# Start-up synchronisation between constant building and the scalar engine in a hand-scheduled conditional-weights kernel (split-float32 GEMM, sorted steps, five engines)

A Trainium2 kernel in raw Bass, reviewed for correctness before it was run.

## The reference

~~~python
import numpy as np
import jax
import jax.numpy as jnp
def _softmax(x, axis=-1):
    return jax.nn.softmax(x, axis=axis)
def _gelu(x):
    return jax.nn.gelu(x, approximate=True)
def _silu(x):
    return jax.nn.silu(x)
def _sigmoid(x):
    return jax.nn.sigmoid(x)
def _layernorm(x, axis=-1, eps=1e-05):
    m = jnp.mean(x, axis=axis, keepdims=True)
    v = jnp.var(x, axis=axis, keepdims=True)
    return (x - m) / jnp.sqrt(v + eps)
def _scatter_add(tgt, idx, src, axis=0):
    return tgt.at[idx].add(src)
def _segment_sum(src, seg, n):
    return jax.ops.segment_sum(src, seg, n)
kernel_name = 'mk_cond_resid_d2_seqx_r2_6278c0'
def setup_inputs(seed: int=0):
    np.random.seed(seed)
    _w = jnp.asarray
    def _rec_inputs():
        import jax
        import jax.numpy as jnp
        _rk = jax.random.key(seed)
        x = -7.109e-05 + 0.9999 * jax.random.normal(jax.random.fold_in(_rk, 1), (32, 128, 2048), jnp.float32)
        _lenS = 128 - jax.random.randint(jax.random.fold_in(_rk, 7), (32,), 0, max(1, 128 // 4) + 1, jnp.int32)
        _lenS2 = 128 - jax.random.randint(jax.random.fold_in(_rk, 8), (32,), 0, max(1, 128 // 4) + 1, jnp.int32)
        itok_B_0_15 = jax.random.randint(jax.random.fold_in(_rk, 11), (32,), 0, 16, jnp.int32)
        itok_B_3_7 = jax.random.randint(jax.random.fold_in(_rk, 12), (32,), 3, 8, jnp.int32)
        return (x, itok_B_0_15, itok_B_3_7)
    x, itok_B_0_15, itok_B_3_7 = _rec_inputs()
    def _L0_cond_setup():
        import jax, jax.numpy as jnp
        import numpy as np
        B, C, T = (64, 128, 2048)
        S, D = (16, 128)
        key = jax.random.key(seed)
        k1, k2, k3 = jax.random.split(key, 3)
        x = jax.random.normal(k1, (B, C, T), dtype=jnp.float32)
        condition = jax.random.randint(k2, (B,), 0, S, dtype=jnp.int64)
        bound = float(np.sqrt(6.0 / C))
        weights = jax.random.uniform(k3, (S, C, D), dtype=jnp.float32, minval=-bound, maxval=bound)
        return {'x': x, 'condition': condition, 'weights': weights}
    _L0_cond_all = _L0_cond_setup()
    _L0_cond_in = {k: v for k, v in _L0_cond_all.items() if k in ('weights',)}
    del _L0_cond_all
    def _L1_cond_setup():
        import jax, jax.numpy as jnp
        import numpy as np
        MAX_LORAS, OUT, IN = (8, 2048, 2048)
        B, S = (4, 1024)
        key = jax.random.key(seed)
        k1, k2, k3 = jax.random.split(key, 3)
        x = jax.random.normal(k1, (B, S, IN), dtype=jnp.float32)
        weight = jax.random.normal(k2, (MAX_LORAS, OUT, IN), dtype=jnp.float32) * 0.02
        adapter_ids = jax.random.randint(k3, (B,), 0, MAX_LORAS, dtype=jnp.int32)
        return {'x': x, 'weight': weight, 'adapter_ids': adapter_ids}
    _L1_cond_all = _L1_cond_setup()
    _L1_cond_in = {k: v for k, v in _L1_cond_all.items() if k in ('weight',)}
    del _L1_cond_all
    return {'x': x, 'itok_B_0_15': itok_B_0_15, 'itok_B_3_7': itok_B_3_7, 'L0_cond_weights': _L0_cond_in['weights'], 'L1_cond_weight': _L1_cond_in['weight']}
def reference(x, itok_B_0_15, itok_B_3_7, L0_cond_weights, L1_cond_weight):
    import jax
    import jax.numpy as jnp
    def _L0_cond_ref(x, condition, weights):
        import jax, jax.numpy as jnp
        import numpy as np
        B, C, T = (64, 128, 2048)
        S, D = (16, 128)
        W = weights[condition]
        return jnp.einsum('bct,bcd->bdt', x, W)
    def _L1_cond_ref(x, weight, adapter_ids):
        import jax, jax.numpy as jnp
        import numpy as np
        MAX_LORAS, OUT, IN = (8, 2048, 2048)
        B, S = (4, 1024)
        w = weight[adapter_ids]
        return jnp.einsum('bsi,boi->bso', x, w)
    x = x + _L0_cond_ref(x, itok_B_0_15, L0_cond_weights)
    x = x + _L1_cond_ref(x, L1_cond_weight, itok_B_3_7)
    return x
_drawn_inputs = setup_inputs
def setup_inputs(seed=0):
    import zlib
    import numpy as np
    out = dict(_drawn_inputs(seed))
    spreads = {}
    factors = {}
    for name, (base, spread) in spreads.items():
        noise = np.random.default_rng([zlib.crc32(name.encode()), seed]).standard_normal(out[name].shape)
        drawn = base * np.exp(spread * noise) if base else spread * noise
        out[name] = jnp.asarray(drawn.astype(out[name].dtype))
    for name, factor in factors.items():
        out[name] = (out[name] * factor).astype(out[name].dtype)
    return out
~~~

## The kernel before

This version failed with a data race:

~~~text
RaceCondition: Single-core race (core 0)
WRITE(ident) without proper synchronization with prior op READ(ident) which is Activation instruction #1, but this WRITE is only synchronized with Activation instructions through #0.
Prior Instruction I-348 : ACT Activation wait:S[consts_made]>=1 out=[dt.float32@out_sb0_set:[[512, 128], [1, 1]]] in=[dt.float32@ident_set:[[128, 128], [1, 1]], 0, 1, 0] func=ActivationFunctionType.Copy 
Current Instruction I-279 :  PL TensorScalarAffineSelect out=[dt.float32@ident_set:[[128, 128], [1, 128]]] in=[R[Pool_val_1065353216_280], dt.float32@ident_set:[[128, 128], [1, 128]]] base=0 pattern=[[-1, 128]] channel_multiplier=1 compare_op=AluOpType.not_equal fill_value=nan  update:S[consts_made]++1
~~~

~~~python
from contextlib import ExitStack
import concourse.bass as bass
from concourse import mybir
F32 = mybir.dt.float32
F32R = mybir.dt.float32r
I32 = mybir.dt.int32
ALU = mybir.AluOpType
COPY = mybir.ActivationFunctionType.Copy
AX_X = mybir.AxisListType.X
ds = bass.ds
P = 128
B = 32
T = 2048
NC = 512
CHUNKS = T // NC
STEPS = CHUNKS * B
KB = T // P
SQ = 32
QUAD = P // SQ
PIECES = 4
KP = KB // PIECES
PF = SQ * KP
XF = T // QUAD
OA = NC // SQ
WBUF = KB * NC
HALF = KP * NC // 2
MAXQ = 32
DMA = 16
def build(nc, x, cond, adapter, w0, w1, out):
    ctx = ExitStack()
    with ctx:
        def sb(name, shape, dt=F32):
            return ctx.enter_context(nc.sbuf_tensor(name, shape, dt))
        def ps(name, shape):
            return ctx.enter_context(nc.psum_tensor(name, shape, F32))
        def sem(name):
            return ctx.enter_context(nc.semaphore(name))
        w_high = sb("w_high", [P, 2 * WBUF], F32R)
        w_low = sb("w_low", [P, 2 * WBUF], F32R)
        w_nat = [sb(f"w_nat{s}", [P, OA * PF]) for s in range(2)]
        w_turn = sb("w_turn", [P, KP * NC])
        x_nat = sb("x_nat", [P, QUAD * XF])
        x_turn = sb("x_turn", [P, KB * P])
        x_high = [sb(f"x_high{s}", [P, KB * P], F32R) for s in range(2)]
        x_low = [sb(f"x_low{s}", [P, KB * P], F32R) for s in range(2)]
        z_raw = sb("z_raw", [P, NC])
        z_high = sb("z_high", [P, NC], F32R)
        z_low = sb("z_low", [P, NC], F32R)
        a_full = sb("a_full", [P, P])
        a_high = sb("a_high", [P, P], F32R)
        a_low = sb("a_low", [P, P], F32R)
        out_sb = [sb(f"out_sb{s}", [P, NC]) for s in range(2)]
        ident = sb("ident", [P, P])
        chunk_seq, counting, key_row, not_before, at_step, own, before, before_group, hot = (
            x_turn[:, i * P:(i + 1) * P] for i in range(9))
        by_group = hot[:, 0:2 * MAXQ]
        part_i = sb("part_i", [P, 1], I32)
        seq_i = sb("seq_i", [P, 1], I32)
        quad_i = sb("quad_i", [P, 1], I32)
        ids_row = sb("ids_row", [P, B], I32)
        cond_i = sb("cond_i", [B, 1], I32)
        cols = sb("cols", [P, 15])
        COLS = ["seq", "cond", "result", "group", "first_row", "first_eye", "one",
                "quad", "key", "group_key", "rank", "start", "first", "row", "next_group"]
        def col(first, last=None):
            return cols[:, COLS.index(first):COLS.index(last or first) + 1]
        SEQ, COND, RESULT, GROUP = range(4)
        step_tab = sb("step_tab", [4, STEPS + 2], I32)
        buffer_tab = sb("buffer_tab", [4, STEPS + 2], I32)
        ROW, EYE, FIRST = range(3)
        group_tab = sb("group_tab", [3, 2 * MAXQ + 2], I32)
        z_ps = [ps(f"z_ps{s}", [P, NC]) for s in range(2)]
        out_ps = ps("out_ps", [P, NC])
        group_ps, group_tab_ps, step_ps = z_ps[1][:, 0:1], z_ps[1][0:3, P:P + 2 * MAXQ], z_ps[0][0:4, 0:STEPS]
        ids_loaded = sem("ids_loaded")
        consts_made = sem("consts_made")
        sort_step = sem("sort_step")
        sort_mm = sem("sort_mm")
        group_tables = sem("group_tables")
        step_tables = sem("step_tables")
        w_loaded = [sem(f"w_loaded{s}") for s in range(2)]
        w_diag = sem("w_diag")
        w_half_turned = sem("w_half_turned")
        w_turned = sem("w_turned")
        w_rounded = sem("w_rounded")
        w_ready = sem("w_ready")
        x_loaded = sem("x_loaded")
        x_turned = sem("x_turned")
        x_high_made = sem("x_high_made")
        x_split = sem("x_split")
        a_loaded = sem("a_loaded")
        a_ready = sem("a_ready")
        a_high_made = sem("a_high_made")
        a_split = sem("a_split")
        gemm_done = sem("gemm_done")
        z_copied = sem("z_copied")
        z_split = sem("z_split")
        out_made = sem("out_made")
        out_copied = sem("out_copied")
        out_stored = [sem(f"out_stored{s}") for s in range(2)]
        block = ctx.enter_context(nc.Block())
        def by_step(eng, row, t, most, tab=step_tab):
            return eng.value_load(tab[row:row + 1, ds(t, 1)], min_val=0, max_val=most)
        def of_group(eng, row, q, most):
            return eng.value_load(group_tab[row:row + 1, ds(q, 1)], min_val=0, max_val=most)
        def count_groups(eng):
            return by_step(eng, GROUP, STEPS - 1, MAXQ - 1) + 1
        @block.sync
        def _(sp):
            sp.dma_start(ids_row[:], adapter.partition_broadcast(P)).then_inc(ids_loaded, DMA)
            sp.dma_start(cond_i[:], cond.rearrange("(b o) -> b o", o=1)).then_inc(ids_loaded, DMA)
            sp.wait_ge(group_tables, 1)
            rows = w1.rearrange("e o i -> (e o) i")
            def load_group(q):
                row = of_group(sp, ROW, q, rows.shape[0] - NC)
                chunk = rows[ds(row, NC), :].rearrange("(a p) i -> p a i", p=SQ)
                for m in range(PIECES):
                    s = m % 2
                    sp.wait_ge(w_turned, q * PIECES + m + 1)
                    for b in range(QUAD):
                        i0 = b * (T // QUAD) + m * PF
                        sp.dma_start(w_nat[s][b * SQ:(b + 1) * SQ, :].rearrange("p (a f) -> p a f", f=PF),
                                     chunk[:, :, i0:i0 + PF]).then_inc(w_loaded[s], DMA)
            load_group(0)
            sp.wait_ge(step_tables, 1)
            with sp.Fori(1, count_groups(sp)) as q:
                load_group(q)
        @block.gpsimd
        def _(pool):
            nc.gpsimd.memset(ident[:], 0.0).then_inc(consts_made, 1)
            nc.gpsimd.iota(chunk_seq.rearrange("p (c b) -> p c b", b=B), [[256, CHUNKS], [1, B]], channel_multiplier=0,
                           allow_small_or_imprecise_dtypes=True).then_inc(consts_made, 1)
            nc.gpsimd.iota(counting, [[1, P]], channel_multiplier=0,
                           allow_small_or_imprecise_dtypes=True).then_inc(consts_made, 1)
            nc.gpsimd.iota(part_i[:], [[0, 1]], channel_multiplier=1).then_inc(consts_made, 1)
            pool.wait_ge(consts_made, 1)
            nc.gpsimd.affine_select(out=ident[:], in_=ident[:], compare_op=ALU.not_equal, fill=1.0, base=0,
                                    pattern=[[-1, P]], channel_multiplier=1).then_inc(consts_made, 1)
            pool.wait_ge(consts_made, 5)
            def x_rest(t, s):
                pool.wait_ge(x_high_made, t + 1)
                nc.gpsimd.tensor_tensor(x_low[s][:], x_turn[:], x_high[s][:], ALU.subtract).then_inc(x_split, 1)
            def z_rest(t):
                pool.wait_ge(z_copied, 2 * t + 2)
                nc.gpsimd.tensor_tensor(z_low[:], z_raw[:], z_high[:], ALU.subtract).then_inc(z_split, 1)
            def a_parts(t):
                pool.wait_ge(a_loaded, (t + 1) * DMA)
                nc.gpsimd.tensor_tensor(a_full[:], a_full[:], ident[:], ALU.add).then_inc(a_ready, 1)
                pool.wait_ge(a_high_made, t + 1)
                nc.gpsimd.tensor_tensor(a_low[:], a_full[:], a_high[:], ALU.subtract).then_inc(a_split, 1)
            x_rest(0, 0)
            x_rest(1, 1)
            a_parts(0)
            with pool.Fori(0, STEPS // 2 - 1) as p:
                for s in (1, 0):
                    t = 2 * p + (2 - s)
                    z_rest(t - 1)
                    x_rest(t + 1, 1 - s)
                    a_parts(t)
            z_rest(STEPS - 2)
            a_parts(STEPS - 1)
            z_rest(STEPS - 1)
        @block.scalar
        def _(act):
            act.sem_inc(out_copied, 1)
            def load_x(t):
                b = by_step(act, SEQ, t, B - 1)
                for j in range(QUAD):
                    act.dma_start(x_nat[j * SQ:(j + 1) * SQ, :].rearrange("p (a f) -> p a f", a=QUAD),
                                  x[ds(b, 1), :, j * XF:(j + 1) * XF].rearrange("o (a p) f -> p (o a) f", p=SQ))\
                        .then_inc(x_loaded, DMA)
            def load_a(t):
                c = by_step(act, COND, t, w0.shape[0] - 1)
                act.dma_start(a_full[:], w0[ds(c, 1), :, :].rearrange("o c d -> (o c) d")).then_inc(a_loaded, DMA)
            def take_x(t, s):
                act.wait_ge(x_turned, t + 1)
                nc.scalar.activation(x_high[s][:], x_turn[:], COPY).then_inc(x_high_made, 1)
            def take_z(t, s):
                act.wait_ge(gemm_done, t + 2)
                nc.scalar.activation(z_raw[:], z_ps[s][:], COPY).then_inc(z_copied, 1)
                nc.scalar.activation(z_high[:], z_ps[s][:], COPY).then_inc(z_copied, 1)
            def take_out(t, s, stored):
                at = by_step(act, RESULT, t, B * P * T - NC)
                if stored is not None:
                    act.wait_ge(out_stored[s], stored * DMA)
                act.wait_ge(out_made, t + 1)
                nc.scalar.activation(out_sb[s][:], out_ps[:], COPY).then_inc(out_copied, 1)
                act.wait_ge(out_copied, t + 2)
                act.dma_start(bass.AP(out.tensor, at, [[T, P], [1, NC]]), out_sb[s][:]).then_inc(out_stored[s], DMA)
            def take_a(t):
                act.wait_ge(a_ready, t + 1)
                nc.scalar.activation(a_high[:], a_full[:], COPY).then_inc(a_high_made, 1)
            def beside(t, s, stored, more=True):
                take_z(t - 1, 1 - s)
                act.wait_ge(a_split, t)
                load_a(t)
                if more:
                    take_x(t + 1, 1 - s)
                    load_x(t + 2)
                take_out(t - 1, 1 - s, stored)
                take_a(t)
            act.wait_ge(consts_made, 1)
            nc.scalar.activation(out_sb[0][:, 0:1], ident[:, 0:1], COPY)
            act.wait_ge(step_tables, 1)
            load_x(0)
            load_a(0)
            take_x(0, 0)
            load_x(1)
            for m in range(PIECES):
                for h in range(2):
                    if h == 0:
                        act.wait_ge(w_half_turned, m + 1)
                    else:
                        act.wait_ge(w_turned, m + 3)
                    at = m * KP * NC + h * HALF
                    nc.scalar.activation(w_high[:, at:at + HALF], w_turn[:, h * HALF:(h + 1) * HALF], COPY)\
                        .then_inc(w_rounded, 1)
            take_x(1, 1)
            load_x(2)
            take_a(0)
            beside(1, 1, None)
            beside(2, 0, None)
            with act.Fori(1, STEPS // 2 - 1) as p:
                beside(2 * p + 1, 1, p)
                beside(2 * p + 2, 0, p)
            beside(STEPS - 1, 1, STEPS // 2 - 1, more=False)
            take_z(STEPS - 1, 1)
            take_out(STEPS - 1, 1, STEPS // 2 - 1)
            for s in range(2):
                act.wait_ge(out_stored[s], STEPS // 2 * DMA)
        @block.vector
        def _(dve):
            done = [0]
            def link(instruction):
                done[0] += 1
                instruction.then_inc(sort_step, 1)
                dve.wait_ge(sort_step, done[0])
            dve.sem_inc(w_turned, 2)
            nc.vector.memset(cols[:], 0.0).then_inc(sort_step, 1)
            nc.vector.memset(step_tab[:], 0).then_inc(sort_step, 1)
            done[0] = 2
            dve.wait_ge(consts_made, 5)
            nc.vector.tensor_scalar(seq_i[:], part_i[:], B - 1, None, ALU.bitwise_and).then_inc(sort_step, 1)
            nc.vector.tensor_scalar(quad_i[:], part_i[:], P - B, None, ALU.bitwise_and).then_inc(sort_step, 1)
            done[0] += 2
            dve.wait_ge(sort_step, done[0])
            nc.vector.tensor_copy(col("seq"), seq_i[:]).then_inc(sort_step, 1)
            nc.vector.tensor_copy(col("quad"), quad_i[:]).then_inc(sort_step, 1)
            nc.vector.tensor_scalar(col("result"), quad_i[:], float(NC // B), None, ALU.mult).then_inc(sort_step, 1)
            nc.vector.memset(col("one"), 1.0).then_inc(sort_step, 1)
            done[0] += 4
            dve.wait_ge(sort_step, done[0])
            link(nc.vector.scalar_tensor_tensor(out=col("result"), in0=col("seq"), scalar=float(P * T),
                                                in1=col("result"), op0=ALU.mult, op1=ALU.add))
            dve.wait_ge(ids_loaded, 2 * DMA)
            link(nc.vector.scalar_tensor_tensor(
                out=key_row.rearrange("p (c b) -> p c b", b=B),
                in0=ids_row[:].unsqueeze(1).to_broadcast([P, CHUNKS, B]), scalar=float(B),
                in1=chunk_seq.rearrange("p (c b) -> p c b", b=B), op0=ALU.mult, op1=ALU.add))
            link(nc.vector.tensor_tensor(own, key_row, ident[:], ALU.mult))
            link(nc.vector.reduce_sum(col("key"), own, AX_X))
            nc.vector.tensor_scalar(before, key_row, col("key"), None, ALU.is_lt).then_inc(sort_step, 1)
            nc.vector.tensor_tensor(col("group_key"), col("key"), col("seq"), ALU.subtract).then_inc(sort_step, 1)
            nc.vector.tensor_scalar(not_before, key_row, col("key"), None, ALU.is_ge).then_inc(sort_step, 1)
            done[0] += 3
            dve.wait_ge(sort_step, done[0])
            nc.vector.tensor_scalar(before_group, key_row, col("group_key"), None, ALU.is_lt).then_inc(sort_step, 1)
            nc.vector.reduce_sum(col("rank"), before, AX_X).then_inc(sort_step, 1)
            done[0] += 2
            dve.wait_ge(sort_step, done[0])
            link(nc.vector.reduce_sum(col("start"), before_group, AX_X))
            link(nc.vector.tensor_tensor(col("first"), col("rank"), col("start"), ALU.is_equal))
            assert done[0] == RANKED
            nc.vector.tensor_scalar(at_step, counting, col("rank"), None, ALU.is_equal).then_inc(sort_step, 1)
            nc.vector.tensor_copy(col("cond")[0:B, :], cond_i[:]).then_inc(sort_step, 1)
            nc.vector.tensor_scalar(col("row"), col("quad"), -float(T // B * 256 // B - NC // B), None,
                                    ALU.mult).then_inc(sort_step, 1)
            nc.vector.tensor_tensor(col("first_eye"), col("quad"), col("first"), ALU.mult).then_inc(sort_step, 1)
            done[0] += 4
            dve.wait_ge(sort_step, done[0])
            link(nc.vector.scalar_tensor_tensor(out=col("row"), in0=col("group_key"), scalar=float(T // B),
                                                in1=col("row"), op0=ALU.mult, op1=ALU.add))
            nc.vector.tensor_tensor(col("first_row"), col("row"), col("first"), ALU.mult).then_inc(sort_step, 1)
            dve.wait_ge(sort_mm, 1)
            nc.vector.tensor_scalar(col("group"), group_ps, -1.0, None, ALU.add).then_inc(sort_step, 1)
            nc.vector.tensor_copy(col("next_group"), group_ps).then_inc(sort_step, 1)
            done[0] += 3
            dve.wait_ge(sort_step, done[0])
            nc.vector.tensor_scalar(by_group[:, 0:MAXQ], counting[:, 0:MAXQ], col("group"), None,
                                    ALU.is_equal).then_inc(sort_step, 1)
            nc.vector.tensor_scalar(by_group[:, MAXQ:], counting[:, 0:MAXQ], col("next_group"), None,
                                    ALU.is_ge).then_inc(sort_step, 1)
            done[0] += 2
            assert done[0] == GROUPED
            dve.wait_ge(sort_mm, 2)
            nc.vector.tensor_copy(group_tab[:, 0:2 * MAXQ], group_tab_ps).then_inc(group_tables, 1)
            dve.wait_ge(sort_mm, 3)
            link(nc.vector.tensor_copy(step_tab[:, 0:STEPS], step_ps))
            nc.vector.tensor_scalar(buffer_tab[:], step_tab[:], 1, WBUF.bit_length() - 1, ALU.bitwise_and,
                                    ALU.logical_shift_left).then_inc(step_tables, 1)
            def add_identity(n, m, eye):
                squares = bass.AP(w_nat[m % 2], m * KP * PF, [[OA * PF, P], [PF + SQ, KP], [1, SQ]])
                one = ident[:, ds(eye, SQ)].unsqueeze(1).to_broadcast([P, KP, SQ])
                nc.vector.tensor_tensor(squares, squares, one, ALU.add).then_inc(w_diag, 1)
                dve.wait_ge(w_diag, n + 1)
            def turn(m, r0, r1):
                nat = w_nat[m % 2][:].rearrange("p (a r c) -> p r a c", r=KP, c=SQ)
                turned = w_turn[:].rearrange("p (r a c) -> p r a c", r=KP, c=SQ)
                return nc.vector.transpose(turned[:, r0:r1], nat[:, r0:r1])
            def turn_x(t):
                dve.wait_ge(x_loaded, t * (QUAD * DMA) + QUAD * DMA)
                if not (isinstance(t, int) and t == 0):
                    dve.wait_ge(x_split, t)
                nc.vector.transpose(x_turn[:].rearrange("p (k a c) -> p k a c", a=QUAD, c=SQ),
                                    x_nat[:].rearrange("p (a k c) -> p k a c", a=QUAD, c=SQ))\
                    .then_inc(x_turned, 1)
            eye = of_group(dve, EYE, 0, P - SQ)
            turn_x(0)
            for m in range(PIECES):
                dve.wait_ge(w_loaded[m % 2], (m // 2 + 1) * (QUAD * DMA))
                add_identity(m, m, eye)
                turn(m, 0, KP // 2).then_inc(w_half_turned, 1)
                turn(m, KP // 2, KP).then_inc(w_turned, 1)
                for h in range(2):
                    at = m * KP * NC + h * HALF
                    dve.wait_ge(w_rounded, 2 * m + h + 1)
                    last = nc.vector.tensor_tensor(w_low[:, at:at + HALF], w_turn[:, h * HALF:(h + 1) * HALF],
                                                   w_high[:, at:at + HALF], ALU.subtract)
                last.then_inc(w_ready, 1)
                dve.wait_ge(w_ready, m + 1)
            turn_x(1)
            def prepare(q, buf, eye, pieces):
                for m in pieces:
                    n = q * PIECES + m
                    at = buf * WBUF + m * KP * NC
                    high = w_high[:, at:at + KP * NC]
                    low = w_low[:, at:at + KP * NC]
                    dve.wait_ge(w_loaded[m % 2], (q * 2 + m // 2 + 1) * (QUAD * DMA))
                    add_identity(n, m, eye)
                    turn(m, 0, KP).then_inc(w_turned, 1)
                    dve.wait_ge(w_turned, n + 3)
                    nc.vector.tensor_copy(high, w_turn[:]).then_inc(w_rounded, 1)
                    dve.wait_ge(w_rounded, n + PIECES + 1)
                    nc.vector.tensor_tensor(low, w_turn[:], high, ALU.subtract).then_inc(w_ready, 1)
                    dve.wait_ge(w_ready, n + 1)
            def turn_ahead(start, end):
                with dve.If(end > start):
                    with dve.Fori(start, end) as t:
                        turn_x(t + 2)
            def beside(q, buf, first=False):
                eye = of_group(dve, EYE, q + 1, P - SQ)
                start = of_group(dve, FIRST, q + MAXQ, STEPS - 1)
                if not first:
                    dve.wait_ge(gemm_done, start + 1)
                prepare(q + 1, buf, eye, range(0, PIECES // 2))
                turn_x(start + 2)
                prepare(q + 1, buf, eye, range(PIECES // 2, PIECES))
                turn_ahead(start + 1, of_group(dve, FIRST, q + (MAXQ + 1), STEPS - 1))
            beside(0, 1, first=True)
            with dve.Fori(1, count_groups(dve) - 1, 2) as q:
                beside(q, 0)
                beside(q + 1, 1)
            last_start = of_group(dve, FIRST, count_groups(dve) + (MAXQ - 1), STEPS - 1)
            turn_ahead(last_start, STEPS - 1)
        @block.tensor
        def _(pe):
            pe.sem_inc(gemm_done, 1)
            pe.wait_ge(sort_step, RANKED)
            nc.tensor.matmul(group_ps, not_before, col("first"), start=True, stop=True).then_inc(sort_mm, 1)
            pe.wait_ge(sort_step, GROUPED)
            nc.tensor.matmul(group_tab_ps, col("first_row", "one"), by_group, start=True, stop=True).then_inc(sort_mm, 1)
            nc.tensor.matmul(step_ps, col("seq", "group"), at_step, start=True, stop=True).then_inc(sort_mm, 1)
            pe.wait_ge(step_tables, 1)
            def high_passes(t, s):
                q = by_step(pe, GROUP, t, MAXQ - 1)
                at = by_step(pe, GROUP, t, WBUF, buffer_tab)
                pe.wait_ge(x_high_made, t + 1)
                for k in range(KB):
                    if k % KP == 0:
                        pe.wait_ge(w_ready, q * PIECES + (k // KP + 1))
                    xs = x_high[s][:, k * P:(k + 1) * P]
                    nc.tensor.matmul(z_ps[s][:], xs, w_high[:, ds(at + k * NC, NC)], start=(k == 0), stop=False)
                    nc.tensor.matmul(z_ps[s][:], xs, w_low[:, ds(at + k * NC, NC)], start=False, stop=False)
                return at
            def low_pass(t, s, at):
                pe.wait_ge(x_split, t + 1)
                for k in range(KB):
                    xs = x_low[s][:, k * P:(k + 1) * P]
                    last = nc.tensor.matmul(z_ps[s][:], xs, w_high[:, ds(at + k * NC, NC)],
                                            start=False, stop=(k == KB - 1))
                last.then_inc(gemm_done, 1)
            def by_a(t):
                pe.wait_ge(z_split, t + 1)
                pe.wait_ge(a_split, t + 1)
                pe.wait_ge(out_copied, t + 1)
                nc.tensor.matmul(out_ps[:], a_high[:], z_high[:], start=True, stop=False)
                nc.tensor.matmul(out_ps[:], a_high[:], z_low[:], start=False, stop=False)
                nc.tensor.matmul(out_ps[:], a_low[:], z_high[:], start=False, stop=True).then_inc(out_made, 1)
            def step(t, s):
                at = high_passes(t, s)
                by_a(t - 1)
                low_pass(t, s, at)
            low_pass(0, 0, high_passes(0, 0))
            with nc.Fori(0, STEPS // 2 - 1, engines=(mybir.EngineType.PE,), hint_back_edge=True) as p:
                step(2 * p + 1, 1)
                step(2 * p + 2, 0)
            step(STEPS - 1, 1)
            by_a(STEPS - 1)
RANKED = 19
GROUPED = 29
_INS = ["x", "itok_B_0_15", "itok_B_3_7", "L0_cond_weights", "L1_cond_weight"]
def kernel(**inputs):
    import numpy as np
    import concourse.bacc as bacc
    from concourse.bass_utils import run_bass_kernel_spmd
    nc = bacc.Bacc("TRN2", target_bir_lowering=False, num_devices=1, dynamic_dma_scratch_size=1024)
    arrays, args = {}, []
    for name in _INS:
        a = np.ascontiguousarray(inputs[name])
        arrays[f"in_{name}"] = a
        args.append(nc.dram_tensor(f"in_{name}", a.shape, mybir.dt.from_np(a.dtype), kind="ExternalInput").ap())
    args.append(nc.dram_tensor("out", (B, P, T), F32, kind="ExternalOutput").ap())
    build(nc, *args)
    r = run_bass_kernel_spmd(nc, [arrays], core_ids=[0])
    return r.results[0]["out"]
~~~

## The change

The kernel folds both residual layers into `out = (I + W0)^T · x · (I + W1^T)`. It sorts the 128 (chunk, batch) steps by adapter, so that each 512-row block of `w1` is loaded, transposed and split into high and low parts once per group. Five engines run a software pipeline ordered by hand-written semaphores. This revision makes the scalar engine's early warm-up activation wait until all five constant-building instructions of GpSimd are complete, so that its read of `ident` follows the last write.

~~~diff
--- before.py
+++ after.py
@@ -198,9 +198,9 @@
                     take_x(t + 1, 1 - s)
                     load_x(t + 2)
                 take_out(t - 1, 1 - s, stored)
                 take_a(t)
-            act.wait_ge(consts_made, 1)
+            act.wait_ge(consts_made, 5)
             nc.scalar.activation(out_sb[0][:, 0:1], ident[:, 0:1], COPY)
             act.wait_ge(step_tables, 1)
             load_x(0)
             load_a(0)
~~~

## The check

The check is the build for the chip, then a run in the instruction-level simulator with its race detector on. The run must end, and the outputs must be finite and agree with the reference within bounds. The ways it can end:

A. it passes
B. a data race: two accesses to the same memory (SBUF, PSUM or DRAM) that nothing orders, a PSUM bank conflict among them
C. a semaphore race: a wait that different increments can meet, or an increment or clear that is not ordered with a wait and can change what the wait sees
D. deadlock or hang: instructions wait on each other for ever, whether the build finds the cycle, the simulator stops, or the run times out
E. NaN or inf turns up in an output or on the way
F. wrong values: finite, but they differ from the reference by more than the check allows
G. a read of memory that was never written or still holds another tile's data, or an access out of bounds
H. the build refuses the kernel: no space, an operand or instruction that the hardware rules do not allow, or a check of the builder such as low-precision accumulation
I. the chip stops the program with an error

## The review, before the run

**The edited wait.** Pool increments `consts_made` five times: `memset`, three `iota`s and `affine_select`. It waits on no other engine before the fifth. `act.wait_ge(consts_made, 5)` therefore orders the warm-up read of `ident` after its last write and cannot deadlock. Nothing writes `ident` afterwards. The warm-up write to `out_sb[0][:, 0:1]` carries no increment, but later ACT increments cover it before `take_out(0, 0, None)`. The reported race is closed.

**Buffers, found safe.**
- `x_turn` scratch: `turn_x(0)` follows `dve.wait_ge(sort_mm, 3)`, so PE has read `not_before`, `by_group` and `at_step`. Later turns wait `x_split >= t`.
- `x_high`/`x_low`: rewritten only after `take_z(t - 1)` has seen `gemm_done >= t + 1`.
- `z_raw`, `z_high`, `z_low`, `a_high`, `a_low`: rewritten after `out_made >= t`, directly or through `z_copied` and `a_high_made`.
- `a_full`: reloaded after `a_split >= t`.
- `z_ps[s]`: `by_a(t-2)` waits `z_split`, which follows both ACT reads. The sort's use of these banks ends before `step_tables`.
- `out_ps`: guarded by `out_copied >= t + 1`, seeded with 1.
- `w_high`/`w_low`: `gemm_done >= start + 1` means the previous group's last step is finished.
- `w_nat`: `w_turned` starts at 2, so piece n waits for the turn of piece n-2.

**Counts.** `RANKED` = 19 and `GROUPED` = 29 match the DVE increments. ACT adds 8 to `w_rounded`, and group 1 then waits for 9. Each output slot gets 64 stores, matching the final wait. `load_x(128)` reads a zero table column and is consumed by `turn_x(128)`. The paired DVE loop needs an even group count. Every chunk has the same adapters, so the count is a multiple of four.

**Layout.** The w and x transposes both place `i = b*512 + k*32 + c` on partition `b*32 + c`. `add_identity` hits `i == o` through `eye = 32*chunk`. `row` gives `2048*id + 512*chunk`. `result` stays below 2^23, so it is exact in fp32. High/low splitting keeps the numerics tight.

**Least trust: the condition column.** Partition p stands for chunk `p >> 5`, batch `p & 31`. `seq`, `result` and `group` are filled on all 128 partitions. The condition is loaded only into `cond_i = sb("cond_i", [B, 1], I32)` and copied by `nc.vector.tensor_copy(col("cond")[0:B, :], cond_i[:])`. Partitions 32 to 127 keep the zero of `memset(cols[:], 0.0)`.

The step table is `matmul(step_ps, col("seq", "group"), at_step)`, and `at_step[p, t]` is one only where `rank[p] == t`. The key is `256*chunk + 32*id + b`, so the chunk dominates and partitions 32 to 127 own ranks 32 to 127. Row `COND` is therefore correct for t = 0..31 and zero for t = 32..127.

`load_a(t)` uses `by_step(act, COND, t, ...)` with no reduction of t modulo 32. From step 32 on it loads `w0[0]` for every batch. No other line writes that row or replicates the column.

Every batch whose condition is not 0 thus gets the wrong `W0` in output columns 512 to 2047. `W0` entries are uniform within ±0.217, and contracting 128 of them with z (std about 1.35) gives a term of std about 1.9. The wrong matrix changes most of three quarters of the output by order 2. Index 0 is in range and initialised, so nothing raises an error; the values are finite and wrong.

The earlier run stopped at a start-up instruction, so it says nothing about this path. No race or hang turned up that would stop the run before the comparison.

Chances: A 5%, B 5%, C 2%, D 2%, E 1%, F 82%, G 1%, H 1%, I 1%.

Forecast: F.

## The result

The version gave wrong values.

~~~text
output 0 (32, 128, 2048): relative error 9.706e-01 (under 2e-2 is asked for); farthest at (21, 97, 1352): -9.383745193481445 for 5.232168674468994
~~~

## The repair

A later version passed the same check. Against the failing version:

~~~diff
--- before.py
+++ after.py
@@ -58,7 +58,7 @@
         seq_i = sb("seq_i", [P, 1], I32)
         quad_i = sb("quad_i", [P, 1], I32)
         ids_row = sb("ids_row", [P, B], I32)
-        cond_i = sb("cond_i", [B, 1], I32)
+        cond_i = sb("cond_i", [P, 1], I32)
         cols = sb("cols", [P, 15])
         COLS = ["seq", "cond", "result", "group", "first_row", "first_eye", "one",
                 "quad", "key", "group_key", "rank", "start", "first", "row", "next_group"]
@@ -108,7 +108,7 @@
         @block.sync
         def _(sp):
             sp.dma_start(ids_row[:], adapter.partition_broadcast(P)).then_inc(ids_loaded, DMA)
-            sp.dma_start(cond_i[:], cond.rearrange("(b o) -> b o", o=1)).then_inc(ids_loaded, DMA)
+            sp.dma_start(cond_i[:], bass.AP(cond.tensor, 0, [[0, CHUNKS], [1, B], [1, 1]])).then_inc(ids_loaded, DMA)
             sp.wait_ge(group_tables, 1)
             rows = w1.rearrange("e o i -> (e o) i")
             def load_group(q):
@@ -272,7 +272,7 @@
             link(nc.vector.tensor_tensor(col("first"), col("rank"), col("start"), ALU.is_equal))
             assert done[0] == RANKED
             nc.vector.tensor_scalar(at_step, counting, col("rank"), None, ALU.is_equal).then_inc(sort_step, 1)
-            nc.vector.tensor_copy(col("cond")[0:B, :], cond_i[:]).then_inc(sort_step, 1)
+            nc.vector.tensor_copy(col("cond"), cond_i[:]).then_inc(sort_step, 1)
             nc.vector.tensor_scalar(col("row"), col("quad"), -float(T // B * 256 // B - NC // B), None,
                                     ALU.mult).then_inc(sort_step, 1)
             nc.vector.tensor_tensor(col("first_eye"), col("quad"), col("first"), ALU.mult).then_inc(sort_step, 1)
~~~

## Which parts matter

Each of these was run through the same check:

- only the part of the repair at lines 61 to 61 (from `cond_i = sb("cond_i", [B, 1], I32)`) of the failing version: was refused by the build ("AssertionError: in_.size() = 32, out.size() = 128 in_.shape = (32, 1), out.shape = (128, 1) /   line 423, in kernel: build(nc, *args) /   line 108, in build: @block.sync")
- only the part of the repair at lines 111 to 111 (from `sp.dma_start(cond_i[:], cond.rearrange("(b o) -> b o", o=1)).then_inc(`) of the failing version: was refused by the build ("AssertionError: in_.size() = 128, out.size() = 32 in_.shape = (4, 32, 1), out.shape = (32, 1) /   line 423, in kernel: build(nc, *args) /   line 108, in build: @block.sync")
- only the part of the repair at lines 275 to 275 (from `nc.vector.tensor_copy(col("cond")[0:B, :], cond_i[:]).then_inc(sort_st`) of the failing version: was refused by the build ("AssertionError: tensor_copy partition size mismatch: AP[0] has 128 partitions, AP[1] has 32 partitions /   line 423, in kernel: build(nc, *args) /   line 231, in build: @block.vector")
- the repair without its part at lines 61 to 61 (from `cond_i = sb("cond_i", [B, 1], I32)`) of the failing version: was refused by the build ("AssertionError: in_.size() = 128, out.size() = 32 in_.shape = (4, 32, 1), out.shape = (32, 1) /   line 423, in kernel: build(nc, *args) /   line 108, in build: @block.sync")
- the repair without its part at lines 111 to 111 (from `sp.dma_start(cond_i[:], cond.rearrange("(b o) -> b o", o=1)).then_inc(`) of the failing version: was refused by the build ("AssertionError: in_.size() = 32, out.size() = 128 in_.shape = (32, 1), out.shape = (128, 1) /   line 423, in kernel: build(nc, *args) /   line 108, in build: @block.sync")
- the repair without its part at lines 275 to 275 (from `nc.vector.tensor_copy(col("cond")[0:B, :], cond_i[:]).then_inc(sort_st`) of the failing version: was refused by the build ("AssertionError: tensor_copy partition size mismatch: AP[0] has 32 partitions, AP[1] has 128 partitions /   line 423, in kernel: build(nc, *args) /   line 231, in build: @block.vector")

## Why

**The fault.** The step tables are built from one row per partition. Partition p stands for chunk `p >> 5` and batch `p & 31`. This shows in the masks `B - 1` for `seq_i` and `P - B` for `quad_i`, both applied to all 128 partitions of `part_i`. The columns `seq`, `result` and `group` are filled on all 128 partitions.

The condition is not. Its buffer is `cond_i = sb("cond_i", [B, 1], I32)`, its load brings 32 values, and `nc.vector.tensor_copy(col("cond")[0:B, :], cond_i[:])` writes partitions 0 to 31 only. Partitions 32 to 127 keep the zero from `nc.vector.memset(cols[:], 0.0)`.

**How it reaches the output.** `matmul(step_ps, col("seq", "group"), at_step)` picks, for each step t, the partition whose rank is t. The key is `256*chunk + 32*id + b`. Here `32*id + b` is at most 32·7 + 31 = 255, so the chunk dominates the order. Ranks 0 to 31 therefore come from partitions 0 to 31, and ranks 32 to 127 from partitions 32 to 127.

Row `COND` of `step_tab` is thus right for 32 steps and zero for the other 96. `load_a(t)` uses it directly, so chunks 1 to 3 (output columns 512 to 2047) are computed with `w0[0]`. Only batches whose condition really is 0 escape.

**Fit with the message.** Index 0 is in bounds and initialised, so no earlier check objects. The farthest element, (21, 97, 1352), lies in columns 1024 to 1535, which is chunk 2.

The size fits as well, by an estimate that was not run.
- Entries of `W0` have variance 2/128, so `W0` adds twice z's variance and the output has three times it.
- Putting one random `W0` in place of another gives an error of four times z's variance.
- If about 15/16 of the batches have a nonzero condition, the relative norm error is √(4/3 · 3/4 · 15/16) ≈ 0.97, against 9.706e-01 reported.
- The page does not define the metric or list the conditions, so this is support and not proof.

**The repair.** `cond_i` becomes `[P, 1]`. The DMA reads the 32 ids four times through `[[0, CHUNKS], [1, B], [1, 1]]`, so partition 32·c + b receives the condition of batch b. The copy then fills the whole column. This is a cure: `COND` becomes right for every step, and the version passes.

The three lines form one change. Each alone, and the repair without any one of them, was refused by the build for a size or partition mismatch. Those runs show only that shapes tie the lines together; none of them reached a comparison of values.

**What has no part in it.** The edit under review, `act.wait_ge(consts_made, 5)`, is not among the repaired lines and stays as it was. The earlier version already had the condition lines as they stand here, but its run stopped at the `ident` race before any output was compared.

**Not settled.** No run printed `step_tab` or the error per chunk, so correctness of columns 0 to 511 in the failing run is inferred from the code.

## On a chip

A chip would give the same kind of wrong values, silently: the table row is computed as zero and `w0[0]` is a legal address, so this fault would not stop the program. This rests on the kernel's code; no run on a chip is shown.

## The review in hindsight

The forecast and the cause were both right. The deciding step was to compare the partition extent of every column fed to the step-table matmul: "The condition is loaded only into `cond_i = sb("cond_i", [B, 1], I32)`", beside the columns filled on 128 partitions. The second step was to show from the key that partitions 32 to 127 own ranks 32 to 127, which made the missing values reach real steps.

It also looked for two escapes, a reduction of t modulo 32 in `load_a` and another line that writes the row or replicates the column, and found neither. It noted too that a run stopped at start-up says nothing about later values.

One figure is loose. The std of about 1.9 is that of a single `W0` term, while the error is the difference of two such terms, about 2.7. The conclusion does not depend on it.

## What to carry to other kernels

When several columns feed one permutation or table-building matmul, check that each is filled on every partition that the matmul contracts, not only on the first block. A memset to zero over such a table can hide a missing fill: where zero is a valid index, as here, the fault can show as nothing but wrong values. After a fix for a race at start-up, read the rest of the kernel as untested, because the earlier run never reached a comparison of outputs.
